# A change to a kernel

A Trainium2 kernel in Tile for eight cores. Each change is traced through the code before it is run; then its result is given, and at the end why.

## The inputs

From the reference program:

~~~python
kernel_name = 'mk_prb_d2_jaxref_r4_7aa8d6'
~~~

The reference program's inputs, by name, type and shape, before any split over the cores:

~~~text
L0_attn_x: bfloat16 [2, 2048, 256]
L0_attn_w_qkv: bfloat16 [256, 768]
L0_attn_w_out: bfloat16 [256, 256]
L0_ffn_w1: bfloat16 [1024, 256]
L0_ffn_b1: bfloat16 [1024]
L0_ffn_w2: bfloat16 [256, 1024]
L0_ffn_b2: bfloat16 [256]
L1_attn_time_mix_k: bfloat16 [256]
L1_attn_time_mix_v: bfloat16 [256]
L1_attn_time_mix_r: bfloat16 [256]
L1_attn_W_k: bfloat16 [256, 256]
L1_attn_W_v: bfloat16 [256, 256]
L1_attn_W_r: bfloat16 [256, 256]
L1_attn_W_o: bfloat16 [256, 256]
L1_attn_time_decay: bfloat16 [256]
L1_attn_time_first: bfloat16 [256]
L1_ffn_router: bfloat16 [256, 8]
L1_ffn_experts_gate: bfloat16 [8, 256, 128]
L1_ffn_experts_up: bfloat16 [8, 256, 128]
L1_ffn_experts_down: bfloat16 [8, 128, 256]
L1_ffn_shared_gate: bfloat16 [256, 256]
L1_ffn_shared_up: bfloat16 [256, 256]
L1_ffn_shared_down: bfloat16 [256, 256]
~~~

## The kernel

This version passes the check below. Parts that the changes do not touch are left out, as marked.

~~~python
import numpy as np
import ml_dtypes
import concourse.bass as bass
import concourse.tile as tile
from concourse import mybir
F32 = mybir.dt.float32
BF = mybir.dt.bfloat16
I32 = mybir.dt.int32
ALU = mybir.AluOpType
ACTF = mybir.ActivationFunctionType
P = 128
NCH = 4
CH = 512
BLK = 128
HB = BLK + 1
SL = 130
GROUPS = [list(range(8))]
NEG = -1.0e30
ONES = float(np.array([1.0, 1.0], ml_dtypes.bfloat16).view(np.float32)[0])
def input_shard_spec():
    return {"L0_attn_x": ("core_a", None, None)}
def _tables():
    T, D = 2048, 16
    inv = 1.0 / (10000.0 ** (np.arange(0, D, 2, dtype=np.float32) / np.float32(D)))
    fr = np.outer(np.arange(T, dtype=np.float32), inv.astype(np.float32)).astype(np.float32)
    cos, sin = np.cos(fr).T, np.sin(fr).T
    c16 = np.repeat(cos, 2, axis=0)
    s16 = np.repeat(sin, 2, axis=0).copy()
    s16[0::2] *= -1.0
    tq = np.tile(np.concatenate([c16, s16], 0), (4, 1))
    tc_ = np.tile(c16, (8, 1))
    ts_ = np.tile(s16, (8, 1))
    return [np.ascontiguousarray(a).astype(ml_dtypes.bfloat16) for a in (tq, tc_, ts_)]
class CountedPE:
    def __init__(self, eng):
        self.eng, self.cols = eng, 0.0
    def matmul(self, out, lhsT, rhs, **kw):
        part = lhsT.partition_size() / 128.0 if out.partition_size() > 32 else 0.25
        self.cols += part * out.free_size()
        return self.eng.matmul(out, lhsT=lhsT, rhs=rhs, **kw)
    def transpose(self, out, src, ident):
        self.cols += out.free_size()
        return self.eng.transpose(out, src, ident)
def kernel(tc, ins, outs):
    nc = tc.nc
    out = outs[0]
    V, S, G, SY = nc.vector, nc.scalar, nc.gpsimd, nc.sync
    PE = CountedPE(nc.tensor)
# ... lines 49 to 62 left out
    with ctx:
        cp = ctx.enter_context(tc.sbuf_pool(name="const", bufs=1))
        wk = ctx.enter_context(tc.sbuf_pool(name="work", bufs=2))
        pp = ctx.enter_context(tc.sbuf_pool(name="probs", bufs=5))
        ps_s = ctx.enter_context(tc.psum_pool(name="ps_s", bufs=2))
        ps_pv = ctx.enter_context(tc.psum_pool(name="ps_pv", bufs=1))
        ps_mm = ctx.enter_context(tc.psum_pool(name="ps_mm", bufs=3))
        def mm_tile():
            return ps_mm.tile([P, 512], F32, name="mm")
        def tr_tile():
            t = ps_mm.tile([P, 1024], BF, name="trp", tag="mm")
            return t
        ET = mybir.EngineType
        ctx.enter_context(tc.manual_schedule(engines={ET.PE, ET.Activation, ET.DVE, ET.Pool, ET.SP}))
        def after(inst, dep):
            tc.add_manual_dep(inst.ins if hasattr(inst, "ins") else inst, (dep.ins if hasattr(dep, "ins") else dep).name,
                              mybir.DependencyInfo(mybir.DependencyClass.Sync, mybir.DependencyReason.DATA), reason="order")
        xo = cp.tile([P, 4, 256], BF, name="xo")
        for c in range(4):
            (SY if c == 0 else G).dma_start(out=xo[:, c, :], in_=x[bass.ds(j * BLK + CH * c, BLK), :])
        cst = cp.tile([P, 3 * P], BF, name="cst")
        SY.dma_start(out=cst[:], in_=cst_d[:, :])
        ident, causal, onesm = cst[:, 0:P], cst[:, P:2 * P], cst[:, 2 * P:3 * P]
        wqkv = ins["L0_attn_w_qkv"]
        wraw = cp.tile([P, 2, 3, 64], BF, name="wraw")
        for s in range(3):
            S.dma_start(out=wraw[:, :, s, :], in_=wqkv.rearrange("(k p) c -> p k c", p=P)[:, :, bass.ds(j * 64 + 256 * s, 64)])
        tq = cp.tile([P, 2048], BF, name="tq")
        tcos = cp.tile([P, 2048], BF, name="tcos")
        tsin = cp.tile([P, 2048], BF, name="tsin")
        def rope_load(c):
            for d, t in ((tq_d, tq), (tc_d, tcos), (ts_d, tsin)):
                SY.dma_start(out=t[:, CH * c:CH * (c + 1)], in_=d[:, CH * c:CH * (c + 1)])
        rope_load(0)
        w1n = cp.tile([P, 8, 256], BF, name="w1n")
        def mid_loads(dep):
            after(SY.dma_start(out=w1n[:], in_=ins["L0_ffn_w1"].rearrange("(n p) d -> p n d", p=P)), dep)
            rope_load(1)
        w2n = cp.tile([P, 2, 1024], BF, name="w2n")
        xh = cp.tile([4, 256], BF, name="xh")
        hm = cp.tile([P, 4], F32, name="hm")
        vecb = cp.tile([P, 24], BF, name="vecb")
        vec = cp.tile([P, 24], F32, name="vec")
        wn = cp.tile([P, 4, 2, 256], BF, name="wn")
        wout = cp.tile([P, 4, 256], BF, name="wout")
        gate = cp.tile([P, 2, 8, P], BF, name="gate")
        up = cp.tile([P, 2, 8, P], BF, name="up")
        down = cp.tile([P, 8, 256], BF, name="down")
        sgu = cp.tile([P, 2, 2, 256], BF, name="sgu")
        sdown = cp.tile([P, 2, 256], BF, name="sdown")
        rout = cp.tile([P, 2, 8], BF, name="rout")
        rout32 = cp.tile([P, 2, 8], F32, name="rout32")
# ... lines 115 to 117 left out
        def mid2_loads(dep):
            after(SY.dma_start(out=w2n[:], in_=ins["L0_ffn_w2"].rearrange("(n p) d -> p n d", p=P)), dep)
            SY.dma_start(out=vecb[:, 0:8], in_=ins["L0_ffn_b1"].rearrange("(n p) -> p n", p=P))
            for i, n in enumerate(("L0_ffn_b2", "L1_attn_time_mix_k", "L1_attn_time_mix_v", "L1_attn_time_mix_r",
                                   "L1_attn_time_decay", "L1_attn_time_first")):
                SY.dma_start(out=vecb[:, 8 + 2 * i:10 + 2 * i], in_=ins[n].rearrange("(n p) -> p n", p=P))
            for i, n in enumerate(("W_k", "W_v", "W_r", "W_o")):
                SY.dma_start(out=wn[:, i, :, :], in_=ins["L1_attn_" + n].rearrange("(n p) d -> p n d", p=P))
            SY.dma_start(out=xh[0:1, :], in_=x[bass.ds((j * BLK + 2047) % 2048, 1), :])
            for c in range(1, 4):
                SY.dma_start(out=xh[c:c + 1, :], in_=x[bass.ds(j * BLK + (CH * c - 1), 1), :])
            for hh in range(4):
                SY.dma_start(out=wout[32 * hh:32 * hh + 16, :, :],
                             in_=ins["L0_attn_w_out"].rearrange("(g r) c -> r g c", r=64)[16 * hh:16 * hh + 16, :, :])
            rope_load(2)
        def late_loads(dep):
            after(SY.dma_start(out=hm[:], in_=hm_d[bass.ds(pid, 1), :, :].rearrange("a p f -> (a p) f")), dep)
            SY.dma_start(out=rout[:], in_=ins["L1_ffn_router"].rearrange("(k p) e -> p k e", p=P))
            for t, n in ((gate, "experts_gate"), (up, "experts_up")):
                for k in range(2):
                    SY.dma_start(out=t[:, k, :, :], in_=ins["L1_ffn_" + n][:, k * P:(k + 1) * P, :].rearrange("e p d -> p e d"))
            SY.dma_start(out=down[:], in_=ins["L1_ffn_experts_down"].rearrange("e p d -> p e d"))
            for i, n in enumerate(("shared_gate", "shared_up")):
                SY.dma_start(out=sgu[:, i, :, :], in_=ins["L1_ffn_" + n].rearrange("(k p) d -> p k d", p=P))
            SY.dma_start(out=sdown[:], in_=ins["L1_ffn_shared_down"].rearrange("(k p) d -> p k d", p=P))
            rope_load(3)
        def rsqrt(vin, shape, pool, nm):
            y = pool.tile(shape, F32, name=nm + "y")
            V.tensor_scalar(y[:], vin, 1e-5, None, op0=ALU.add)
            G.tensor_tensor(y[:], y[:], neg_half[:], op=ALU.pow)
            return y
        wqk = cp.tile([P, 2, 3, 4, 32], BF, name="wqk")
        def wqk_prep():
            for k in range(2):
                q4 = wraw[:, k, 0, :].rearrange("p (h d) -> p h d", d=16)
                k4 = wraw[:, k, 1, :].rearrange("p (h d) -> p h d", d=16)
                for dst, lo, src, sw in ((0, 0, q4, 0), (0, 16, q4, 1), (1, 0, k4, 0), (1, 16, k4, 0), (2, 0, k4, 1), (2, 16, k4, 1)):
                    o = wqk[:, k, dst, :, lo:lo + 16]
                    if sw:
                        G.tensor_copy(o[:, :, 0:16:2], src[:, :, 1:16:2])
                        V.tensor_copy(o[:, :, 1:16:2], src[:, :, 0:16:2])
                    else:
                        (V if lo == 0 else G).tensor_copy(o, src)
        qT = cp.tile([P, 2048], BF, name="qT")
        kTz = [cp.tile([P, 2048], BF, name=f"kT{i}") for i in range(2)]
        half_mask = cp.tile([P, 2], F32, name="half_mask")
        head_ones = cp.tile([P, 4], BF, name="head_ones")
        nrm = cp.tile([P, 4], F32, name="nrm")
        obuf = cp.tile([P, 4 * CH], BF, name="obuf")
        vv = cp.tile([P, 16, 4, 32], BF, name="vv")
        xs = [cp.tile([P, 2, P], BF, name=f"xs{c}") for c in range(4)]
        xg = [cp.tile([P, 8, 2, P], BF, name=f"xg{c}") for c in range(4)]
        xlast = cp.tile([P, 40, 2], BF, name="xlast")
        eps = cp.tile([P, 1], F32, name="eps")
        V.memset(eps[:], 1e-5)
        neg_half = cp.tile([P, 2], F32, name="neg_half")
        V.memset(neg_half[:], -0.5)
        def ownln(c0, c1, between=None):
            n_ = c1 - c0
            st = wk.tile([P, n_, 6], F32, name=f"st{c0}", bufs=1)
            mv = wk.tile([P, n_, 2], F32, name=f"mv{c0}", bufs=1)
# ... lines 179 to 182 left out
            rs = wk.tile([P, n_], F32, name=f"rs{c0}", bufs=1)
# ... lines 184 to 187 left out
            xn = wk.tile([P, n_, 256], BF, name=f"xn{c0}", bufs=1)
            for n in range(n_):
                V.tensor_scalar(xn[:, n, :], xo[:, c0 + n, :], mv[:, n, 0:1], rs[:, n:n + 1], op0=ALU.subtract, op1=ALU.mult)
            for n in range(n_):
                tp = tr_tile()
                for m in range(2):
                    PE.transpose(tp[:, m * P:(m + 1) * P], xn[:, n, m * P:(m + 1) * P], ident)
                last = S.copy(xs[c0 + n][:], tp[:, 0:256].rearrange("p (m t) -> p m t", m=2))
            return last
        def xgather(c):
            with tc.collective(replica_groups=GROUPS, shared_outs=[xg[c][:]], sems=1) as cc:
                (sem,) = cc.sems
                inc = cc.remote_dma_broadcast_einops(xg[c][:], xs[c][:], remote_sem=sem, repeat="R p k t -> S p R k t")
                cc.wait_inc(sem, inc, acquire=[xg[c][:]])
        def xlast_copy(c):
            return G.tensor_copy(xlast[:, 8 + 8 * c:16 + 8 * c, :], xg[c][:, :, :, P - 1])
        def prep(c):
            tcols = slice(CH * c, CH * (c + 1))
            def xr(k):
                return xg[c][:, bass.ds(grp * 4, 4), k, :]
            def proj(w):
                pt = mm_tile()
                for k in range(2):
                    PE.matmul(pt[:], lhsT=wqk[:, k, w, :, :].rearrange("p h d -> p (h d)"), rhs=xr(k), start=(k == 0), stop=(k == 1))
                return pt
            V.tensor_tensor(qT[:, tcols], proj(0)[:], tq[:, tcols], op=ALU.mult)
            sqq = wk.tile([P, 2, CH], BF, name="sqq", bufs=1)
            G.tensor_tensor(sqq[:, 0, :], qT[:, tcols], qT[:, tcols], op=ALU.mult)
            yield 1
            ka = wk.tile([P, CH], BF, name="ka", bufs=1)
            V.tensor_tensor(ka[:], proj(1)[:], tcos[:, tcols], op=ALU.mult)
            yield 1
            kb = wk.tile([P, CH], BF, name="kb", bufs=1)
            V.tensor_tensor(kb[:], proj(2)[:], tsin[:, tcols], op=ALU.mult)
            V.tensor_tensor(ka[:], ka[:], kb[:], op=ALU.add)
            G.tensor_tensor(sqq[:, 1, :], ka[:], ka[:], op=ALU.mult)
            for i in range(2):
                V.tensor_scalar(kTz[i][:, tcols], ka[:], half_mask[:, i:i + 1], None, op0=ALU.mult)
            yield 1
            pv = mm_tile()
            for n in range(4):
                for k in range(2):
                    PE.matmul(pv[:, n * 64:(n + 1) * 64], lhsT=xg[c][:, bass.ds(grp * 4 + n, 1), k, :].rearrange("p a t -> p (a t)"), rhs=wraw[:, k, 2, :],
                              start=(k == 0), stop=(k == 1))
            V.tensor_copy(vv[:, 4 * c:4 * c + 4, :, 0:16], pv[:, 0:256].rearrange("p (n h d) -> p n h d", n=4, h=4))
            yield 1
            for i in range(2):
                for n in range(4):
                    PE.matmul(pv[:, 256 + 16 * i + 4 * n:260 + 16 * i + 4 * n], lhsT=sqq[:, i, n * P:(n + 1) * P], rhs=head_ones[:],
                              start=True, stop=True, skip_group_check=True)
            V.tensor_reduce(nrm[:, c:c + 1], pv[:, 256:288], axis=mybir.AxisListType.X, op=ALU.max)
            yield 1
        osend = [cp.tile([P, 8, SL], BF, name=f"osend{i}") for i in range(2)]
        ohalo = cp.tile([P, 1], BF, name="ohalo")
        V.memset(ohalo[:], 0.0)
        recvs = [cp.tile([P, 8, SL], BF, name=f"recv{i}") for i in range(3)]
        pvts = {}
        def qk(c, kb, hp):
            r = kb - 4 * c
            qs = 128 * r if r > 0 else 0
            n = 512 - qs
            sc = ps_s.tile([P, 2, 512], F32, name="sc")
            for h2 in range(2):
                rows = slice(64 * h2, 64 * h2 + 64)
                PE.matmul(sc[:, h2, 0:n], lhsT=kTz[hp][rows, kb * P:(kb + 1) * P],
                          rhs=qT[rows, CH * c + qs:CH * (c + 1)], start=True, stop=(r < 0), skip_group_check=True)
            if r >= 0:
                for h2 in range(2):
                    PE.matmul(sc[:, h2, 0:P], lhsT=ident, rhs=causal, start=False, stop=True, skip_group_check=True)
            pr = pp.tile([P, 2, 512], BF, name="pr")
            S.activation(pr[:, :, 0:n], sc[:, :, 0:n], ACTF.Exp, scale=0.25)
            return pr
        def pv_mm(c, kb, prs):
            r = kb - 4 * c
            qs = 128 * r if r > 0 else 0
            n = 512 - qs
            if kb == 0:
                pvts[c] = ps_pv.tile([P, 512], F32, name="pvt")
            pvt = pvts[c]
            for hp in range(2):
                for h2 in range(2):
                    h = hp + 2 * h2
                    PE.matmul(pvt[32 * h:32 * h + 32, qs:512], lhsT=vv[:, kb, h, :], rhs=prs[hp][:, h2, 0:n],
                              start=(kb == 0), stop=(kb == 4 * c + 3), skip_group_check=True)
        safe = {}
        def normalise(pvt, dst):
            ot = wk.tile([P, 16, 32], F32, name="ot", bufs=1)
            V.transpose(ot[:].rearrange("p b r -> p (b r)"), pvt[:])
            rc = wk.tile([P, 16], F32, name="rc")
            V.reciprocal(rc[:], ot[:, :, 16])
            yield 1
            V.tensor_tensor(on[:, :, 0:16], ot[:, :, 0:16], rc[:].unsqueeze(2).to_broadcast([P, 16, 16]), op=ALU.mult)
            V.transpose(dst, on[:].rearrange("p b r -> p (b r)"))
        def norm(c):
            slot = CH * (c % 2)
            yield from normalise(pvts[c], obuf[:, slot:slot + CH])
            yield 1
            os_ = osend[c % 2]
            own = os_[:, bass.ds(grp * 4, 4), :]
            off = slot if c < 2 else safe["flag"] * (2 * CH) + slot
            ob = obuf[:, slot:slot + CH] if c < 2 else obuf[:, bass.ds(off, CH)]
            V.tensor_copy(own[:, :, 1:HB], ob.rearrange("p (s t) -> p s t", s=4))
            V.tensor_copy(own[:, 1:4, 0:1], ob.rearrange("p (s t) -> p s t", s=4)[:, 0:3, P - 1:P])
            V.tensor_copy(own[:, 0:1, 0:1], ohalo[:].unsqueeze(1))
            V.tensor_copy(ohalo[:], obuf[:, slot + 511:slot + 512] if c < 2 else obuf[:, bass.ds(off + 511, 1)])
            rv = recvs[c % 3]
            with tc.collective(replica_groups=GROUPS, shared_outs=[rv[:]], sems=1) as cc:
                (sem,) = cc.sems
                inc = cc.remote_dma_broadcast_einops(rv[:], os_[:], remote_sem=sem, rearrange="R p S t -> S p R t")
                cc.wait_inc(sem, inc, acquire=[rv[:]])
            yield 1
        def guard_flag():
            ind = wk.tile([P, 1], BF, name="ind", bufs=1)
            mx = wk.tile([P, 1], F32, name="gmx", bufs=1)
            V.tensor_reduce(mx[:], nrm[:], axis=mybir.AxisListType.X, op=ALU.max)
            V.tensor_scalar(ind[:], mx[:], 240.0, None, op0=ALU.is_gt)
            pt = mm_tile()
            PE.matmul(pt[0:1, 0:1], lhsT=ind[:], rhs=head_sum[:], start=True, stop=True)
            fl = wk.tile([1, 1], I32, name="fl", bufs=1)
            V.tensor_scalar(fl[:], pt[0:1, 0:1], 1.0, None, op0=ALU.min)
            safe["flag"] = nc.values_load(fl[0:1, 0:1], engines=[ET.PE, ET.Activation, ET.DVE, ET.Pool, ET.SP], min_val=0, max_val=1)
        def safe_attention():
            pr = xg[0][:].rearrange("p a k t -> p (a k t)")
            prT = xg[1][:].rearrange("p a k t -> p (a k) t")
            for c in range(4):
                pvt = ps_pv.tile([P, 512], F32, name="pvt")
                for qb in range(4):
                    g = 4 * c + qb
                    nk = g + 1
                    for h in range(4):
                        hp, rows = h % 2, slice(64 * (h // 2), 64 * (h // 2) + 64)
                        tiles = []
                        for s in range((nk + 3) // 4):
                            if s % 2 == 0:
                                tiles.append(ps_s.tile([P, 2, 512], F32, name="sc"))
                            n = min(512, nk * P - 512 * s)
                            last = s == (nk - 1) // 4
                            PE.matmul(tiles[-1][:, s % 2, 0:n], lhsT=qT[rows, g * P:(g + 1) * P], rhs=kTz[hp][rows, 512 * s:512 * s + n],
                                      start=True, stop=not last, skip_group_check=True)
                            if last:
                                PE.matmul(tiles[-1][:, s % 2, n - P:n], lhsT=causal, rhs=ident, start=False, stop=True, skip_group_check=True)
                        m = wk.tile([P, 4], F32, name="rowmax")
                        flat = []
                        for i, t in enumerate(tiles):
                            flat.append(t[:].rearrange("p b n -> p (b n)")[:, 0:min(1024, nk * P - 1024 * i)])
                            V.tensor_reduce(m[:, i:i + 1], flat[-1], axis=mybir.AxisListType.X, op=ALU.max)
                        if len(tiles) == 2:
                            V.tensor_tensor(m[:, 0:1], m[:, 0:1], m[:, 1:2], op=ALU.max)
                        V.tensor_scalar(m[:, 2:3], m[:, 0:1], -0.25, None, op0=ALU.mult)
                        for i, f in enumerate(flat):
                            S.activation(pr[:, 1024 * i:1024 * i + f.free_size()], f, ACTF.Exp, scale=0.25, bias=m[:, 2:3])
                        for b0 in range(0, nk, 8):
                            tp = tr_tile()
                            nb = min(8, nk - b0)
                            for b in range(nb):
                                PE.transpose(tp[:, b * P:(b + 1) * P], pr[:, (b0 + b) * P:(b0 + b + 1) * P], ident)
                            V.tensor_copy(prT[:, b0:b0 + nb, :].rearrange("p a t -> p (a t)"), tp[:, 0:nb * P])
                        for kb in range(nk):
                            PE.matmul(pvt[32 * h:32 * h + 32, qb * P:(qb + 1) * P], lhsT=vv[:, kb, h, :], rhs=prT[:, kb, :],
                                      start=(kb == 0), stop=(kb == nk - 1), skip_group_check=True)
                for _ in normalise(pvt, obuf[:, CH * c:CH * (c + 1)]):
                    pass
        def guard():
            with tc.If(safe["flag"] > 0):
                safe_attention()
        w1T = cp.tile([P, 2, 1024], BF, name="w1T")
        w2T = cp.tile([P, 8, 256], BF, name="w2T")
        hg = wk.tile([P, 8, 2, 2 * HB], BF, name="hg", bufs=1)
        al1 = cp.tile([P, 8], F32, name="al1")
        wAB = cp.tile([P, 3, 2, 2, 256], BF, name="wAB")
        woT = cp.tile([P, 2, 256], BF, name="woT")
        woc = cp.tile([P, 4, 256], BF, name="woc")
        fb = cp.tile([P, 2, 4, HB], F32, name="fb")
        fbc = cp.tile([P, 2, 4, HB], F32, name="fbc")
        wdec_rep = cp.tile([P, 2, P], F32, name="wdec_rep")
        w128 = cp.tile([P, 2, 4], F32, name="w128")
        wcum = cp.tile([P, 2, P], F32, name="wcum")
        uwc = cp.tile([P, 8], F32, name="uwc")
        on = cp.tile([P, 16, 32], BF, name="on")
        al2 = cp.tile([P, 2], F32, name="al2")
        om = cp.tile([P, 6], F32, name="om")
        rsum = cp.tile([P, 4], F32, name="rsum")
        fbb = cp.tile([P, 2, 4, HB], BF, name="fbb")
        def memsets():
# ... lines 372 to 376 left out
            G.memset(xlast[:, 0:8, :], 0.0)
            G.memset(head_ones[:], 0.0)
            for h in range(4):
                G.memset(head_ones[32 * h:32 * h + 32, h:h + 1], 1.0)
            for i in range(2):
                for h in range(4):
                    G.memset(half_mask[32 * h:32 * h + 32, i:i + 1], float(h % 2 == i))
            G.memset(on[:, :, 16:32], 0.0)
        def memsets2():
            dep = G.memset(zz[:], 0.0)
            G.memset(pcar[:], NEG)
            G.memset(qcar[:], 0.0)
            for i in range(2):
                G.memset(qls[i][:, :, 0:1], 0.0)
                G.memset(qas[i][:, :, 0:1], 1.0)
            return dep
        sg1, sg2 = hg[:].rearrange("p m h t -> p (m h t)")[:, 0:2048].rearrange("p (n d) -> p n d", n=8), w2n
        def abs_mean(dst, src, n, step, size):
            for i in range(0, n, step):
                V.tensor_reduce(dst[:, i:i + step], src[:, i:i + step, :], axis=mybir.AxisListType.X, op=ALU.add, apply_absolute_value=True)
                yield 1
            G.tensor_scalar(dst[:], dst[:], 1.0 / size, None, op0=ALU.mult)
        def wprep():
            for m in range(2):
                tp = tr_tile()
                for n in range(8):
                    PE.transpose(tp[:, n * P:(n + 1) * P], sg1[:, n, m * P:(m + 1) * P], ident)
                V.tensor_copy(w1T[:, m, :], tp[:])
                yield 1
            yield from abs_mean(al2, w2n, 2, 1, 1024)
            S.activation(sg2[:], w2n[:], ACTF.Sign)
            yield 1
            for n in range(2):
                tp = tr_tile()
                for kk in range(8):
                    PE.transpose(tp[:, kk * P:(kk + 1) * P], sg2[:, n, kk * P:(kk + 1) * P], ident)
                V.tensor_copy(w2T[:, :, n * P:(n + 1) * P], tp[:].rearrange("p (k d) -> p k d", k=8))
                yield 1
        def wprep2():
            consts()
            yield 1
            for i in range(4):
                tp = tr_tile()
                for m in range(2):
                    for n in range(2):
                        PE.transpose(tp[:, m * 256 + n * P:m * 256 + (n + 1) * P], wn[:, i, n, m * P:(m + 1) * P], ident)
                for m in range(2):
                    src = tp[:, m * 256:(m + 1) * 256]
                    if i == 3:
                        V.tensor_scalar(woT[:, m, :], src, 0.5 / (1.0 + 1e-9), None, op0=ALU.mult)
                    else:
                        V.tensor_scalar(wAB[:, i, 0, m, :], src, mixv[i][:, m:m + 1], None, op0=ALU.mult)
                        V.tensor_scalar(wAB[:, i, 1, m, :], src, om[:, 2 * i + m:2 * i + m + 1], None, op0=ALU.mult)
                yield 1
            for g in range(0, 4, 2):
                V.tensor_reduce(rsum[:, g:g + 2], wout[:, g:g + 2, :], axis=mybir.AxisListType.X, op=ALU.add)
                yield 1
            V.tensor_scalar(rsum[:], rsum[:], 1.0 / 256, None, op0=ALU.mult)
            for g in range(4):
                V.tensor_scalar(woc[:, g, :], wout[:, g, :], rsum[:, g:g + 1], None, op0=ALU.subtract)
            for m in range(2):
                V.tensor_tensor_scan(wcum[:, m, :], wdec_rep[:, m, :], zz[:], 0.0, op0=ALU.add, op1=ALU.add)
            G.tensor_copy(rout32[:], rout[:])
            G.tensor_scalar(sdown[:], sdown[:], 0.5, None, op0=ALU.mult)
            yield 1
        def consts():
            G.tensor_copy(vec[:, 0:20], vecb[:, 0:20])
            for m in range(2):
                G.tensor_scalar(wdec_rep[:, m, :], zz[:], wdec[:, m:m + 1], None, op0=ALU.add)
            G.tensor_scalar(w128[:], wdec_rep[:, :, 0:4], 128.0, None, op0=ALU.mult)
            uw = wk.tile([P, 2], F32, name="uw", bufs=1)
            G.tensor_tensor(uw[:], wdec, ufirst, op=ALU.add)
            G.tensor_scalar(uwc[:, 0:2], uw[:], 30.0, None, op0=ALU.add)
            G.tensor_scalar(uwc[:, 2:4], uw[:], -30.0, None, op0=ALU.add)
            G.tensor_scalar(uwc[:, 4:6], uw[:], -0.5, None, op0=ALU.mult)
            G.tensor_scalar(uwc[:, 6:8], wdec, -1.0, None, op0=ALU.mult)
            G.tensor_scalar(om[:], vec[:, 10:16], -1.0, 1.0, op0=ALU.mult, op1=ALU.add)
        def ffn_in():
            for c in range(4):
                G.tensor_copy(xno[:, :, c, 1:HB], xs[c][:])
                G.tensor_copy(xno[:, :, c, 0:1], xlast[:, bass.ds(grp * 4 + (j + 3) % 4 + (j + 3) // 4 * 8 + 8 * c, 1), :].rearrange("p a k -> p k a"))
            yield 1
            for m in range(2):
                tp = tr_tile()
                for c in range(4):
                    PE.transpose(tp[:, c * P:(c + 1) * P], xo[:, c, m * P:(m + 1) * P], ident)
                PE.transpose(tp[:, 512:516], xh[:, m * P:(m + 1) * P], ident[0:4, 0:4])
                V.tensor_copy(xoT[:, m, :, 1:HB], tp[:, 0:512].rearrange("p (c t) -> p c t", c=4))
                V.tensor_copy(xoT[:, m, :, 0:1], tp[:, 512:516].unsqueeze(2))
                yield 1
        xno = wk.tile([P, 2, 4, HB], BF, name="xno", bufs=1)
        xoT = wk.tile([P, 2, 4, HB], BF, name="xoT", bufs=1)
        def ffn_hidden(m):
            if True:
                ph = ps_s.tile([P, 2, 512], F32, name="sc")
                for half in range(2):
                    for k in range(2):
                        PE.matmul(ph[:, half, 0:2 * HB], lhsT=w1T[:, k, m * P:(m + 1) * P],
                                  rhs=xno[:, k, 2 * half:2 * half + 2, :].rearrange("p c t -> p (c t)"), start=(k == 0), stop=(k == 1))
                S.activation(hg[:, m, :, :], ph[:, :, 0:2 * HB], ACTF.Gelu, bias=b1[:, m:m + 1], scale=al1[:, m:m + 1])
        def ffn_out():
            for half in range(2):
                for n in range(2):
                    pf = mm_tile()
                    for k in range(8):
                        PE.matmul(pf[:, 0:2 * HB], lhsT=w2T[:, k, n * P:(n + 1) * P], rhs=hg[:, k, half, :], start=(k == 0), stop=(k == 7))
                    V.scalar_tensor_tensor(fb[:, n, 2 * half:2 * half + 2, :].rearrange("p c t -> p (c t)"), pf[:, 0:2 * HB], al2[:, n:n + 1],
                                           xoT[:, n, 2 * half:2 * half + 2, :].rearrange("p c t -> p (c t)"), op0=ALU.mult, op1=ALU.add)
                    V.tensor_scalar(fbb[:, n, 2 * half:2 * half + 2, :].rearrange("p c t -> p (c t)"), fb[:, n, 2 * half:2 * half + 2, :].rearrange("p c t -> p (c t)"),
                                    b2[:, n:n + 1], None, op0=ALU.add)
                    yield 1
                pm = mm_tile()
                for n in range(2):
                    PE.matmul(pm[:, 0:2 * HB], lhsT=onesm, rhs=fbb[:, n, 2 * half:2 * half + 2, :].rearrange("p c t -> p (c t)"), start=(n == 0), stop=(n == 1))
                for n in range(2):
                    V.scalar_tensor_tensor(fbc[:, n, 2 * half:2 * half + 2, :].rearrange("p c t -> p (c t)"),
                                           fb[:, n, 2 * half:2 * half + 2, :].rearrange("p c t -> p (c t)"), b2[:, n:n + 1], pm[:, 0:2 * HB],
                                           op0=ALU.add, op1=ALU.subtract)
                yield 1
        pcar = cp.tile([P, 2, 1], F32, name="pcar")
        qcar = cp.tile([P, 2, 1], F32, name="qcar")
        zz = cp.tile([P, P], F32, name="zz")
        qls = [cp.tile([P, 2, P + 1], F32, name=f"ql{i}") for i in range(2)]
        qas = [cp.tile([P, 2, P + 1], F32, name=f"qa{i}") for i in range(2)]
        def exchange(src, shape, nm):
            dst = wk.tile([P, 8] + shape, F32, name=nm)
            with tc.collective(replica_groups=GROUPS, shared_outs=[dst[:]], sems=1) as cc:
                (sem,) = cc.sems
                inc = cc.remote_dma_broadcast_einops(dst[:], src[:], remote_sem=sem, repeat="R p f -> S p R f")
                cc.wait_inc(sem, inc, acquire=[dst[:]])
            return dst
        def piece(c):
# ... lines 509 to 511 left out
            E = V if tail else G
            def mm_tile():
                return ps_s.tile([P, 2, 512], F32, name="sc")[:, 0, :] if tail else ps_mm.tile([P, 512], F32, name="mm")[:]
# ... lines 515 to 519 left out
            xc = wk.tile([P, 2, HB], F32, name="xc")
            V.tensor_tensor(xc[:], pa.rearrange("p (n t) -> p n t", n=2)[:, :, 0:HB], fbc[:, :, c, :], op=ALU.add)
            sq = wk.tile([P, 2, HB], BF, name="sq")
# ... lines 523 to 530 left out
            rsh = wk.tile([P, 2], BF, name="rsh")
# ... lines 532 to 538 left out
            xb = wk.tile([P, 2, HB], BF, name="xn1b")
# ... lines 540 to 544 left out
            xnf = wk.tile([P, 2, P], F32, name="xn1f")
# ... lines 546 to 548 left out
            for i in range(3):
# ... lines 550 to 561 left out
                if i == 1:
                    kv = wk.tile([P, 2, 2, P], F32, name="kv")
                    V.tensor_copy(kv[:].rearrange("p a e t -> p (a e t)"), pkv)
                    kk, v_ = kv[:, 0], kv[:, 1]
                    pl = wk.tile([P, 2, P + 1], F32, name="pl")
                    for m in range(2):
                        V.tensor_tensor_scan(pl[:, m, 1:], wdec_rep[:, m, :], kk[:, m, :], NEG, op0=ALU.add, op1=ALU.max)
                    pe_ = wk.tile([P, 2], F32, name="pend")
# ... lines 570 to 574 left out
            rt = wk.tile([P, 2, P], F32, name="rt")
            S.activation(rt[:], pr3[:, 0:256].rearrange("p (e t) -> p e t", e=2), ACTF.Tanh, scale=0.5)
            lg = wk.tile([P, 8], F32, name="lg")
            V.tensor_copy(lg[:], pr3[:, 256:264])
            kw = wk.tile([P, 2, P], F32, name="kw", bufs=1)
            for m in range(2):
                V.tensor_scalar(kw[:, m, :], kk[:, m, :], uwc[:, 6 + m:7 + m], None, op0=ALU.add)
            acts = wk.tile([P, 10, P], BF, name="acts")
            def gu(g, which):
                units = list(range(4 * g, min(4 * g + 4, 10)))
                pt = mm_tile()
                for ui, u in enumerate(units):
                    for k in range(2):
                        lt = (gate, up)[which][:, k, u, :] if u < 8 else sgu[:, which, k, (u - 8) * P:(u - 7) * P]
                        PE.matmul(pt[:, ui * P:(ui + 1) * P], lhsT=lt, rhs=xb[:, k, 1:HB], start=(k == 0), stop=(k == 1))
                return pt
            def gate_act(g, pg):
                w = 512 if g < 2 else 256
                th = wk.tile([P, 512], BF, name="th")
                S.activation(th[:, 0:w], pg[:, 0:w], ACTF.Tanh, scale=0.5)
                s1 = wk.tile([P, 512], BF, name="s1")
                V.scalar_tensor_tensor(s1[:, 0:w], th[:, 0:w], 1.0, pg[:, 0:w], op0=ALU.add, op1=ALU.mult)
                return s1
            def up_act(g, s1, pu):
                w = 512 if g < 2 else 256
                units = list(range(4 * g, min(4 * g + 4, 10)))
                V.tensor_tensor(acts[:, units[0]:units[0] + len(units), :].rearrange("p e t -> p (e t)"), s1[:, 0:w], pu[:, 0:w], op=ALU.mult)
            yield 1
            t8 = wk.tile([P, 8], F32, name="t8")
            V.max(t8[:], lg[:])
            nm = wk.tile([P, 1], F32, name="nm")
# ... lines 606 to 608 left out
            ex = wk.tile([P, 8], F32, name="ex")
            sm = wk.tile([P, 1], F32, name="sm")
# ... lines 611 to 614 left out
            chain = wk.tile([P, 2, 5], F32, name="pchain")
# ... lines 616 to 621 left out
            d2 = wk.tile([P, 2, P], F32, name="d2", bufs=1)
            V.tensor_tensor(d2[:], pl[:, :, 0:P], kw[:], op=ALU.subtract)
            ee = wk.tile([P, 3, 2, P], F32, name="ee")
# ... lines 625 to 639 left out
            snv = wk.tile([P, 2, P], F32, name="snv", bufs=1)
# ... lines 641 to 644 left out
            qe = wk.tile([P, 4], F32, name="qe")
# ... lines 646 to 653 left out
            gg = wk.tile([P, 2, P], F32, name="gg")
            E.tensor_tensor(gg[:], ql[:, :, 0:P], v_, op=ALU.subtract)
            if tail:
                V.scalar_tensor_tensor(gg[:], th1, 1.0, gg[:], op0=ALU.add, op1=ALU.mult)
                V.scalar_tensor_tensor(gg[:], gg[:], 0.5, v_, op0=ALU.mult, op1=ALU.add)
                V.scalar_tensor_tensor(gg[:], rt[:], 1.0, gg[:], op0=ALU.add, op1=ALU.mult)
            else:
                G.tensor_scalar(th1, th1, 1.0, 0.5, op0=ALU.add, op1=ALU.mult)
                G.tensor_scalar(rt[:], rt[:], 1.0, None, op0=ALU.add)
# ... lines 663 to 668 left out
            cf = wk.tile([P, 8], F32, name="cf")
            V.scalar_tensor_tensor(cf[:], lg[:], t8[:, 1:2], ex[:], op0=ALU.is_ge, op1=ALU.mult)
            cfb = wk.tile([P, 8], BF, name="cfb")
            V.tensor_scalar(cfb[:], cf[:], sm[:], 0.5, op0=ALU.mult, op1=ALU.mult)
            hh = wk.tile([P, 2, P], F32, name="hh")
            if tail:
                V.scalar_tensor_tensor(hh[:], th1, 1.0, qa[:, :, 0:P], op0=ALU.add, op1=ALU.mult)
                V.scalar_tensor_tensor(hh[:], rt[:], 1.0, hh[:], op0=ALU.add, op1=ALU.mult)
            else:
                G.tensor_tensor(hh[:], th1, qa[:, :, 0:P], op=ALU.mult)
                G.tensor_tensor(hh[:], hh[:], rt[:], op=ALU.mult)
# ... lines 680 to 682 left out
            for hf in range(2):
                pc = mm_tile()
                for e4 in range(4):
                    e = hf * 4 + e4
                    PE.matmul(pc[:, e4 * P:(e4 + 1) * P], lhsT=cfb[:, e:e + 1].to_broadcast([P, P]), rhs=ident, start=True, stop=True)
                V.tensor_tensor(acts[:, 4 * hf:4 * hf + 4, :].rearrange("p e t -> p (e t)"), acts[:, 4 * hf:4 * hf + 4, :].rearrange("p e t -> p (e t)"), pc, op=ALU.mult)
                if hf == 0:
                    up_act(2, s1, pu)
                yield (1, "Q") if hf else 1
            qch = wk.tile([P, 2, 5], F32, name="qch")
            V.tensor_copy(qch[:, :, 0:1], qcar[:])
            for m in range(2):
                V.tensor_tensor_scan(qch[:, m, 1:5], qall[:, bass.ds(grp * 4, 4), m], qall[:, bass.ds(grp * 4, 4), 2 + m], qch[:, m, 0:1],
                                     op0=ALU.mult, op1=ALU.add)
            qi = wk.tile([P, 2, 1], F32, name="qi")
            V.tensor_scalar(qi[:], qch[:, :, bass.ds(j, 1)], 0.5 if tail else 1.0, None, op0=ALU.mult)
            y = wk.tile([P, 2, P], BF, name="y")
            for m in range(2):
# ... lines 701 to 703 left out
            yield 1
            po = mm_tile()
            for r in range(4):
                PE.matmul(po[:, 0:256], lhsT=own[r][:, 1:HB], rhs=wout[:, r, :], start=(r == 0), stop=False, skip_group_check=True)
            for k in range(2):
                PE.matmul(po[:, k * P:(k + 1) * P], lhsT=fbb[:, k, c, 1:HB], rhs=ident, start=False, stop=False, skip_group_check=True)
            yield 1
            for e in range(8):
                PE.matmul(po[:, 0:256], lhsT=acts[:, e, :], rhs=down[:, e, :], start=False, stop=False, skip_group_check=True)
                if e == 3:
                    yield 1
            yield 1
            for k in range(2):
                PE.matmul(po[:, 0:256], lhsT=acts[:, 8 + k, :], rhs=sdown[:, k, :], start=False, stop=False, skip_group_check=True)
            for k in range(2):
                PE.matmul(po[:, 0:256], lhsT=y[:, k, :], rhs=woT[:, k, :], start=False, stop=(k == 1), skip_group_check=True)
            fo = wk.tile([P, 256], BF, name="fo")
            V.tensor_copy(fo[:], po[:, 0:256])
            fall = wk.tile([P, 8, 256], BF, name="fall", bufs=1)
            with tc.collective(replica_groups=GROUPS, shared_outs=[fall[:]], sems=1) as cc:
                (sem,) = cc.sems
                inc = cc.remote_dma_broadcast_einops(fall[:], fo[:], remote_sem=sem, repeat="R p f -> S p R f")
                cc.wait_inc(sem, inc, acquire=[fall[:]])
            marks[c].add("E")
            for b in range(2):
                SY.dma_start(out=out[b, CH * c:CH * (c + 1), :].rearrange("(r p) f -> p r f", p=P), in_=fall[:, 4 * b:4 * b + 4, :])
            yield 1
        def run(*gens):
            for g in gens:
                for _ in g:
                    pass
        head_sum = cp.tile([P, 1], BF, name="head_sum")
        V.memset(head_sum[:], 1.0)
        wz = cp.tile([P, 512], BF, name="wz")
        V.memset(wz[:], 0.0)
        pwz = ps_pv.tile([P, 512], F32, name="pvt")
        def warm(n):
            for _ in range(n):
                PE.matmul(pwz[:], lhsT=wz[:, 0:P], rhs=wz[:], start=True, stop=True, skip_group_check=True)
# ... lines 743 to 746 left out
        xgather(0)
        warm(9)
        ownln(1, 4, wqk_prep)
        xgather(1)
        mid2_loads(memsets2())
        S.activation(sg1, w1n[:], ACTF.Sign)
        run(prep(0))
        HALF = 1.0
        marks = [set() for _ in range(4)]
        pcs = []
        clock = [0.0]
        active = []
        class Filler:
            def __init__(self, gen, chunk=None, after=None):
                self.gen, self.chunk, self.at, self.need, self.done, self.after = gen, chunk, clock[0], None, False, after
            def ready(self):
                if self.after is not None:
                    if not self.after.done:
                        return False
                    self.after, self.at = None, clock[0] + 3.0
                if self.at > clock[0] + 1e-6:
                    return False
                if self.chunk is not None and self.chunk >= 2 and "E" not in marks[self.chunk - 2]:
                    return False
                return self.need is None or self.chunk == 0 or self.need in marks[self.chunk - 1]
            def step(self):
                try:
                    d = next(self.gen)
                    d, self.need = d if isinstance(d, tuple) else (d, None)
                    self.at = clock[0] + d
                except StopIteration:
                    self.done = True
                    if self in active:
                        active.remove(self)
        def add(gen, chunk=None, after=None, front=False):
            f = Filler(gen, chunk, after)
            active.insert(0, f) if front else active.append(f)
            return f
        def pump(n=1):
            got = 0
            while got < n:
                for f in active:
                    if f.ready():
                        f.step()
                        if not f.done:
                            got += 1
                        break
                else:
                    return got
            return got
        def drain(fillers):
            for f in fillers:
                while not f.done:
                    f.step()
        def keep_busy():
            PE.cols = min(PE.cols - 850, 300)
            while PE.cols < -100.0:
                n = min(512, int(-PE.cols) // 64 * 64 + 64)
                PE.matmul(ps_mm.tile([P, 512], F32, name="mm")[:, 0:n], lhsT=wz[:, 0:P], rhs=wz[:, 0:n], start=True, stop=True, skip_group_check=True)
        prev = None
        must = {}
        for c in range(4):
            if c == 0:
                must[0] = add(prep(1))
                fal = add(abs_mean(al1, w1n, 8, 4, 256))
                fw = add(wprep())
            elif c == 1:
                fi = add(ffn_in())
                fi.at = clock[0] + 4.0
                w2 = add(wprep2())
                must[1] = add(prep(2))
                must[1].at = clock[0] + 4.0
                must[2] = add(prep(3))
                must[2].at = clock[0] + 6.0
            for kb in range(4 * c + 4):
                if (c, kb) == (1, 4):
                    drain([fal, fi, fw])
                    for m in range(8):
                        ffn_hidden(m)
                        clock[0] += HALF
                        pump(1)
                    fo_ = add(ffn_out(), front=True)
                prs = [qk(c, kb, 0)]
                clock[0] += HALF
                pump(1)
                keep_busy()
                prs.append(qk(c, kb, 1))
                if prev is not None:
                    pv_mm(*prev)
                    if prev[0] != c:
                        if c == 1:
                            xgather(2)
                            xgather(3)
                        nf = add(norm(c - 1), front=True)
                        nf.step()
                        if c == 1:
                            nf.step()
                            active.remove(nf)
                            nf0 = nf
                        if c == 2:
                            guard_flag()
                            nf.step()
                            guard()
                            drain([nf0, nf, fo_])
                            pcs.append(add(piece(0), 0))
                        if c >= 2:
                            pcs.append(add(piece(c - 1), c - 1, nf))
                if (c, kb) == (1, 1):
                    for i in range(4):
                        dep = xlast_copy(i)
                    late_loads(dep)
                prev = (c, kb, prs)
                clock[0] += HALF
                pump(2)
                keep_busy()
            if c in must:
                drain([must[c]])
            if c == 1:
                drain([w2, must[2]])
        pv_mm(*prev)
        run(norm(3))
        while "E" not in marks[1]:
            clock[0] += HALF
            pump(1)
        pcs.append(add(piece(3), 3, front=True))
        while active:
            clock[0] += HALF
            pump(1)
~~~

## The check

Each version is built for the chip and then run in the instruction-level simulator with its race detector on. The run must end, and the outputs must be finite and agree with the reference within bounds. A version can fail by a data race, a semaphore race, a deadlock, NaN or inf, wrong values, a read of memory that it has not written, or a refusal by the build. The simulator fills memory that was never written with NaN and refuses most reads of bytes that still belong to an earlier tile. Tile gives a tile its slot at its first write; tiles of one tag take their slots in the order in which the code first writes them, while other ready work may be reordered; a deadlock over slots is found when the kernel is built.

## Change 1, to the kernel above

~~~diff
--- before.py
+++ after.py
@@ -163,7 +163,7 @@
         half_mask = cp.tile([P, 2], F32, name="half_mask")
         head_ones = cp.tile([P, 4], BF, name="head_ones")
         nrm = cp.tile([P, 4], F32, name="nrm")
-        obuf = cp.tile([P, 4 * CH], BF, name="obuf")
+        obuf = cp.tile([P, 3 * CH], BF, name="obuf")
         vv = cp.tile([P, 16, 4, 32], BF, name="vv")
         xs = [cp.tile([P, 2, P], BF, name=f"xs{c}") for c in range(4)]
         xg = [cp.tile([P, 8, 2, P], BF, name=f"xg{c}") for c in range(4)]
@@ -211,8 +211,6 @@
                     PE.matmul(pt[:], lhsT=wqk[:, k, w, :, :].rearrange("p h d -> p (h d)"), rhs=xr(k), start=(k == 0), stop=(k == 1))
                 return pt
             V.tensor_tensor(qT[:, tcols], proj(0)[:], tq[:, tcols], op=ALU.mult)
-            sqq = wk.tile([P, 2, CH], BF, name="sqq", bufs=1)
-            G.tensor_tensor(sqq[:, 0, :], qT[:, tcols], qT[:, tcols], op=ALU.mult)
             yield 1
             ka = wk.tile([P, CH], BF, name="ka", bufs=1)
             V.tensor_tensor(ka[:], proj(1)[:], tcos[:, tcols], op=ALU.mult)
@@ -220,7 +218,6 @@
             kb = wk.tile([P, CH], BF, name="kb", bufs=1)
             V.tensor_tensor(kb[:], proj(2)[:], tsin[:, tcols], op=ALU.mult)
             V.tensor_tensor(ka[:], ka[:], kb[:], op=ALU.add)
-            G.tensor_tensor(sqq[:, 1, :], ka[:], ka[:], op=ALU.mult)
             for i in range(2):
                 V.tensor_scalar(kTz[i][:, tcols], ka[:], half_mask[:, i:i + 1], None, op0=ALU.mult)
             yield 1
@@ -231,11 +228,16 @@
                               start=(k == 0), stop=(k == 1))
             V.tensor_copy(vv[:, 4 * c:4 * c + 4, :, 0:16], pv[:, 0:256].rearrange("p (n h d) -> p n h d", n=4, h=4))
             yield 1
+            sqq = wk.tile([P, 2, CH], BF, name="sqq", bufs=1)
+            V.tensor_tensor(sqq[:, 0, :], qT[:, tcols], qT[:, tcols], op=ALU.mult)
+            V.tensor_tensor(sqq[:, 1, :], ka[:], ka[:], op=ALU.mult)
+            yield 1
+            pv = mm_tile()
             for i in range(2):
                 for n in range(4):
-                    PE.matmul(pv[:, 256 + 16 * i + 4 * n:260 + 16 * i + 4 * n], lhsT=sqq[:, i, n * P:(n + 1) * P], rhs=head_ones[:],
+                    PE.matmul(pv[:, 16 * i + 4 * n:16 * i + 4 * n + 4], lhsT=sqq[:, i, n * P:(n + 1) * P], rhs=head_ones[:],
                               start=True, stop=True, skip_group_check=True)
-            V.tensor_reduce(nrm[:, c:c + 1], pv[:, 256:288], axis=mybir.AxisListType.X, op=ALU.max)
+            V.tensor_reduce(nrm[:, c:c + 1], pv[:, 0:32], axis=mybir.AxisListType.X, op=ALU.max)
             yield 1
         osend = [cp.tile([P, 8, SL], BF, name=f"osend{i}") for i in range(2)]
         ohalo = cp.tile([P, 1], BF, name="ohalo")
@@ -284,33 +286,33 @@
             yield 1
             os_ = osend[c % 2]
             own = os_[:, bass.ds(grp * 4, 4), :]
-            off = slot if c < 2 else safe["flag"] * (2 * CH) + slot
-            ob = obuf[:, slot:slot + CH] if c < 2 else obuf[:, bass.ds(off, CH)]
+            off = safe[c // 2] * CH + slot if c % 2 else slot
+            ob = obuf[:, bass.ds(off, CH)] if c % 2 else obuf[:, slot:slot + CH]
             V.tensor_copy(own[:, :, 1:HB], ob.rearrange("p (s t) -> p s t", s=4))
             V.tensor_copy(own[:, 1:4, 0:1], ob.rearrange("p (s t) -> p s t", s=4)[:, 0:3, P - 1:P])
             V.tensor_copy(own[:, 0:1, 0:1], ohalo[:].unsqueeze(1))
-            V.tensor_copy(ohalo[:], obuf[:, slot + 511:slot + 512] if c < 2 else obuf[:, bass.ds(off + 511, 1)])
+            V.tensor_copy(ohalo[:], obuf[:, bass.ds(off + 511, 1)] if c % 2 else obuf[:, slot + 511:slot + 512])
             rv = recvs[c % 3]
             with tc.collective(replica_groups=GROUPS, shared_outs=[rv[:]], sems=1) as cc:
                 (sem,) = cc.sems
                 inc = cc.remote_dma_broadcast_einops(rv[:], os_[:], remote_sem=sem, rearrange="R p S t -> S p R t")
                 cc.wait_inc(sem, inc, acquire=[rv[:]])
             yield 1
-        def guard_flag():
-            ind = wk.tile([P, 1], BF, name="ind", bufs=1)
-            mx = wk.tile([P, 1], F32, name="gmx", bufs=1)
-            V.tensor_reduce(mx[:], nrm[:], axis=mybir.AxisListType.X, op=ALU.max)
+        def guard_flag(pair):
+            ind = wk.tile([P, 1], BF, name="ind")
+            mx = wk.tile([P, 1], F32, name="gmx")
+            V.tensor_reduce(mx[:], nrm[:, 0:2 * pair + 2], axis=mybir.AxisListType.X, op=ALU.max)
             V.tensor_scalar(ind[:], mx[:], 240.0, None, op0=ALU.is_gt)
             pt = mm_tile()
             PE.matmul(pt[0:1, 0:1], lhsT=ind[:], rhs=head_sum[:], start=True, stop=True)
-            fl = wk.tile([1, 1], I32, name="fl", bufs=1)
+            fl = wk.tile([1, 1], I32, name="fl")
             V.tensor_scalar(fl[:], pt[0:1, 0:1], 1.0, None, op0=ALU.min)
-            safe["flag"] = nc.values_load(fl[0:1, 0:1], engines=[ET.PE, ET.Activation, ET.DVE, ET.Pool, ET.SP], min_val=0, max_val=1)
-        def safe_attention():
+            safe[pair] = nc.values_load(fl[0:1, 0:1], engines=[ET.PE, ET.Activation, ET.DVE], min_val=0, max_val=1)
+        def safe_attention(pair):
             pr = xg[0][:].rearrange("p a k t -> p (a k t)")
             prT = xg[1][:].rearrange("p a k t -> p (a k) t")
-            for c in range(4):
-                pvt = ps_pv.tile([P, 512], F32, name="pvt")
+            for c in (2 * pair, 2 * pair + 1):
+                pvt = ps_mm.tile([P, 512], F32, name="mm")
                 for qb in range(4):
                     g = 4 * c + qb
                     nk = g + 1
@@ -345,11 +347,11 @@
                         for kb in range(nk):
                             PE.matmul(pvt[32 * h:32 * h + 32, qb * P:(qb + 1) * P], lhsT=vv[:, kb, h, :], rhs=prT[:, kb, :],
                                       start=(kb == 0), stop=(kb == nk - 1), skip_group_check=True)
-                for _ in normalise(pvt, obuf[:, CH * c:CH * (c + 1)]):
+                for _ in normalise(pvt, obuf[:, 2 * CH:3 * CH] if c % 2 else obuf[:, 0:CH]):
                     pass
-        def guard():
-            with tc.If(safe["flag"] > 0):
-                safe_attention()
+        def guard(pair):
+            with tc.If(safe[pair] > 0, preferred_fallthrough_block=False):
+                safe_attention(pair)
         w1T = cp.tile([P, 2, 1024], BF, name="w1T")
         w2T = cp.tile([P, 8, 256], BF, name="w2T")
         hg = wk.tile([P, 8, 2, 2 * HB], BF, name="hg", bufs=1)
@@ -750,7 +752,9 @@
         xgather(1)
         mid2_loads(memsets2())
         S.activation(sg1, w1n[:], ACTF.Sign)
-        run(prep(0))
+        p0 = prep(0)
+        for _ in range(4):
+            next(p0)
         HALF = 1.0
         marks = [set() for _ in range(4)]
         pcs = []
@@ -804,28 +808,33 @@
                 n = min(512, int(-PE.cols) // 64 * 64 + 64)
                 PE.matmul(ps_mm.tile([P, 512], F32, name="mm")[:, 0:n], lhsT=wz[:, 0:P], rhs=wz[:, 0:n], start=True, stop=True, skip_group_check=True)
         prev = None
-        must = {}
         for c in range(4):
             if c == 0:
-                must[0] = add(prep(1))
+                pf, p1 = add(p0), add(prep(1))
                 fal = add(abs_mean(al1, w1n, 8, 4, 256))
                 fw = add(wprep())
+                must = [pf, p1]
             elif c == 1:
                 fi = add(ffn_in())
                 fi.at = clock[0] + 4.0
                 w2 = add(wprep2())
-                must[1] = add(prep(2))
-                must[1].at = clock[0] + 4.0
-                must[2] = add(prep(3))
-                must[2].at = clock[0] + 6.0
+                must = [add(prep(2)), w2]
+                must[0].at = clock[0] + 4.0
+            elif c == 2:
+                must = [add(prep(3))]
+            else:
+                must = []
             for kb in range(4 * c + 4):
                 if (c, kb) == (1, 4):
                     drain([fal, fi, fw])
+                    guard(0)
+                    active.insert(0, nf)
                     for m in range(8):
                         ffn_hidden(m)
                         clock[0] += HALF
                         pump(1)
                     fo_ = add(ffn_out(), front=True)
+                    pcs.append(add(piece(0), 0, fo_))
                 prs = [qk(c, kb, 0)]
                 clock[0] += HALF
                 pump(1)
@@ -842,13 +851,10 @@
                         if c == 1:
                             nf.step()
                             active.remove(nf)
-                            nf0 = nf
-                        if c == 2:
-                            guard_flag()
+                            guard_flag(0)
+                        if c == 3:
                             nf.step()
-                            guard()
-                            drain([nf0, nf, fo_])
-                            pcs.append(add(piece(0), 0))
+                            guard(1)
                         if c >= 2:
                             pcs.append(add(piece(c - 1), c - 1, nf))
                 if (c, kb) == (1, 1):
@@ -859,10 +865,9 @@
                 clock[0] += HALF
                 pump(2)
                 keep_busy()
-            if c in must:
-                drain([must[c]])
-            if c == 1:
-                drain([w2, must[2]])
+            drain(must)
+            if c == 2:
+                guard_flag(1)
         pv_mm(*prev)
         run(norm(3))
         while "E" not in marks[1]:
~~~

### Trace

1. The diff, in order.
 - `obuf` shrinks from 4*CH to 3*CH columns (2048 to 1536).
 - `prep`: both `sqq` squares move from G to V, into a later step after the `vv` copy. The norm matmuls get a second `mm` tile, columns 0:32 instead of 256:288.
 - `norm`: the register offset is used for odd c only, from `safe[c // 2]`.
 - `guard_flag`, `safe_attention` and `guard` take a pair. The flag is loaded on PE, Activation and DVE. `pvt` inside the guard moves from `ps_pv` to tag `mm` (3 slots).
 - Main program: `prep(0)` is run for four steps and its rest becomes a filler. `prep(3)` moves to c=2. `guard(0)` is at (1,4), `guard(1)` at c=3. `piece(0)` follows `fo_`. `drain([nf0, nf, fo_])` is gone.

2. `obuf` indices. For odd c, `slot` = 512 and `off = safe[c // 2] * CH + slot` is 512 or 1024. `bass.ds(off, CH)` ends at 1024 or 1536, and `off + 511` is at most 1535, inside 1536. The guard writes `obuf[:, 2 * CH:3 * CH] if c % 2 else obuf[:, 0:CH]`. Odd chunks therefore find the safe result at 1024, and even chunks find it over the ordinary one at 0. The indices agree.

3. Does each norm read `obuf` on the right side of its guard? `norm(0)` takes two steps at (1,0), the second writing `obuf[:, 0:512]`, and leaves `active`. `guard(0)` comes at (1,4), and only then does `active.insert(0, nf)` let step 3 read 0:512. `norm(1)` writes 512:1024 during c=2 and reads at 512 or 1024, after `guard(0)`. `norm(2)` takes two steps at c=3, then `guard(1)`, and reads later. `norm(3)` runs last and uses `safe[1]`. Its write at 512 follows the read by `norm(1)`, which sits at the front in c=2 and ends there. `ohalo` is passed on in the order 0, 1, 2, 3.

4. `nrm` and the flags. `guard_flag(0)` reduces `nrm[:, 0:2]`; `drain(must)` with `must = [pf, p1]` completes both columns at the end of c=0. `guard_flag(1)` reduces 0:4 after `prep(3)` is drained at the end of c=2. In the new tile, 16*i + 4*n with width 4 covers 0..31, exactly the columns that `pv[:, 0:32]` reduces. Every column read has been written.

5. `ka` and `sqq` have one slot each, and `prep(0)` now leaves the last read of `ka` for after the switch to a filler. Can `prep(1)` take `ka` first? At clock 1 `pf` steps and writes `sqq` from `ka`. At 2 `pf` issues the norm matmuls and `p1` takes its first step. `p1` reaches `ka` at 3 and `sqq` at 6. `prep(2)` is drained before `prep(3)` is created. No slot is wanted while its last reader is still unissued.

6. Operands. `sqq` on V is a two-input SBUF operation over all partitions, both inputs starting in partition 0, so the start quadrants agree as the Trainium skill's VectorE page asks. In the guard, `pvt` is fp32 [P, 512], 2 KiB, one bank. The four heads write quadrants 32*h. Within a quadrant, each `start` clears bits of groups that are already complete, and only bits, as the PSUM page says. The guard body uses PE, V and S only, which are the engines that get the flag. The dynamic reads in `norm` are all V. Whether `If` accepts `preferred_fallthrough_block` is not visible.

7. Does `piece(0)` start before `wprep2` has written `wAB`, `woT` and `woc`? By hand, c=0 covers clocks 1 to 8; `fw` gets its first step at 8. In c=1, `fw` steps at 9 to 14, and `w2` gets step 1 at 10, issuing `consts`. `fi` starts at 12, after the `xlast_copy` calls issued between 11 and 12. `w2` step 2 is at 16. At (1,4) the eight `ffn_hidden` rounds are clocks 17 to 24: `nf` step 3 at 17, `w2` steps 3 to 8 at 18 to 23, and `w2` ends at 24. Then `fo_` occupies 25 to 30 and ends at 31. `piece(0)` sees `after` done at 32, sets `at` = 35, and first steps at 36, after `norm(1)` ends. The removed drain covered `nf0` (done by 18), `nf` and `fo_` (done at 31). `piece(0)` therefore follows all its printed producers.

8. Scratch in the guards. `xg[0]` and `xg[1]` are overwritten by `pr` and `prT`. Their other readers, `prep(0)`, `prep(1)` and `xlast_copy(0)` and `(1)`, are all issued before (1,4). `prep(2)` and `prep(3)` read `xg[2]` and `xg[3]`. For pair 1, nk reaches 16, so `pr` needs 2048 columns, and 8*2*128 = 2048. The `sc` tiles of `qk` are consumed by their own Exp, leaving both slots for the guard. `ot` is free because `norm(2)` has done step 2.

9. Slots of `mm` in `guard(0)`. `pvt` holds one slot from its first matmul through `normalise`, and each `tp` needs another, so two must be obtainable. Active then are `w2` and `prep(2)`, which consume each `mm` tile in the step that writes it. `fal`, `fi` and `fw` are drained. `piece(0)` does not exist yet. All three slots come free.

10. Slots of `mm` in `guard(1)`, at clock 57. `piece(0)` has had about 22 clocks in which to step, and `piece(1)`, starting at 44 because `prep(3)` ends at 40 and its `at` becomes 43, has had about 7 steps. A non-tail piece draws on the same tag, and `po` is held across three yields. If two tiles were held there, the guard's `tp` would take the third, `pvt` would take it next, and the following `tp` would wait on a piece step issued only after the guard: a deadlock at build. Does that happen? The two pieces would each have to hold one. `piece(1)` is near its seventh step, past the early part whose lines (509 to 561) are partly left out. In the printed early part, `pa` is read by the `xc` add and `pkv` is copied into `kv`. If `piece(0)` has ended, only one piece is left. The printed lines do not show two held tiles; this stays the open risk.

11. Buffers reused across chunks. `recvs[c % 3]` is reused by `norm(3)` at the end; `piece(0)` now starts through `fo_` instead of through the old drain, and it has all of c=2 and c=3 in which to read `recvs[0]`. `osend[0]` is rewritten by `norm(2)` at c=3, long after the send of `norm(0)` at 17. The order of collectives is the same on every core, since none stands inside an `If`. `prep(3)` uses the tables of `rope_load(3)`, issued in `late_loads` at (1,1).

12. Weighing. No printed line yields a race, an unwritten read or a wrong index. `must` still forces every later `prep`, 1 to 3, before the chunk that needs it. The riskiest new access is the guard's `pvt` in tag `mm` at `guard(1)` while pieces are open. For pair 0 it closes with `drain([fal, fi, fw])` and no piece alive; for pair 1 it rests on at most one `mm` tile being open. The riskiest data access, `obuf[:, bass.ds(off, CH)]`, closes with `off = safe[c // 2] * CH + slot if c % 2 else slot`. The forecast is a pass, with a slot deadlock in `guard(1)` as the main alternative.

Verdict before the run: it passes the check (chance of passing: 66 in 100).

### Result

The version deadlocked.

~~~text
concourse.bass_interp.DeadlockException: Deadlock detected!
Tile trp_2168 (needed by I-2153, BassTileConditionalBlock from kernel.py::353) is waiting for a slot of tag 'mm' of pool 'ps_mm' (bufs=3); only 1 of that tag's slots is held (by mm_2098), but this control-flow block can't start until as many are free as its body uses.
If the tiles on a line above must be live at the same time, raise bufs= for their tag or give some of them another tag.
Core 0, ins I-3528, InstTensorCopy from kernel.py::291 deadlocked waiting for instruction I-2768, InstStreamTranspose from kernel.py::282 to complete in instruction I-3528
Core 0, ins I-3528, InstTensorCopy from kernel.py::291 deadlocked waiting for instruction I-2153, BassTileConditionalBlock from kernel.py::353 to start in instruction I-3528
Core 0, ins I-3529, InstTensorCopy from kernel.py::292 deadlocked waiting for instruction I-2768, InstStreamTranspose from kernel.py::282 to complete in instruction I-3529
Core 0, ins I-3529, InstTensorCopy from kernel.py::292 deadlocked waiting for instruction I-3528, InstTensorCopy from kernel.py::291 to complete in instruction I-3529
Core 0, ins I-3530, InstTensorCopy from kernel.py::293 deadlocked waiting for instruction I-3529, InstTensorCopy from kernel.py::292 to complete in instruction I-3530
Core 0, ins I-3530, InstTensorCopy from kernel.py::293 deadlocked waiting for instruction I-3528, InstTensorCopy from kernel.py::291 to complete in instruction I-3530
Core 0, ins I-3531, InstTensorCopy from kernel.py::294 deadlocked waiting for instruction I-2768, InstStreamTranspose from kernel.py::282 to complete in instruction I-3531
Core 0, ins I-3531, InstTensorCopy from kernel.py::294 deadlocked waiting for instruction I-3530, InstTensorCopy from kernel.py::293 to complete in instruction I-3531
Core 0, ins I-3534, InstRemoteDMABroadcastHostgenTriggerAnt from kernel.py::298 deadlocked waiting for instruction I-3529, InstTensorCopy from kernel.py::292 to complete in instruction I-3534
[cut]
~~~

## Trying a fix

The message says that the block I-2153 cannot start because its body's `mm` tiles need all three slots, and mm_2098 holds one. Counting tiles and instructions from I-2153 with nk = 9 puts the first `tp` at trp_2168 and chunk 2's last `V.transpose` at I-2768, so this is `guard(1)`; I-3528 is the `own` copy of `norm(2)`. The holder likely belongs to an open piece, whose readers are issued after the guard. Step 10 asked for two held tiles, but one suffices. Placing `guard(1)` amid pieces set this off. Its body must use no `mm` slot. Tag `sc` is free there, since both Exp calls are issued, and so is `pvt`, since `norm(2)` has read `pvts[2]`. In `guard(0)`, `pvts[1]` is live, so pair 0 keeps `mm`. The message is cut.

~~~diff
--- before.py
+++ after.py
@@ -313,5 +313,5 @@
             prT = xg[1][:].rearrange("p a k t -> p (a k) t")
             for c in (2 * pair, 2 * pair + 1):
-                pvt = ps_mm.tile([P, 512], F32, name="mm")
+                pvt = ps_pv.tile([P, 512], F32, name="pvt") if pair else mm_tile()
                 for qb in range(4):
                     g = 4 * c + qb
@@ -340,5 +340,5 @@
                             S.activation(pr[:, 1024 * i:1024 * i + f.free_size()], f, ACTF.Exp, scale=0.25, bias=m[:, 2:3])
                         for b0 in range(0, nk, 8):
-                            tp = tr_tile()
+                            tp = ps_s.tile([P, 2, 1024], BF, name="trs", tag="sc")[:, 0, :]
                             nb = min(8, nk - b0)
                             for b in range(nb):
~~~

`guard(1)` now asks for two `sc` slots and the one `pvt` slot, all of whose earlier readers stand before it, so an open piece cannot block it. Inside the body each `trs` follows the Exp calls that free the score tiles. The `trs` tile has the 4 KiB of `sc`, so PSUM stays at eight banks. The risk left is a fault in the later piece order that the deadlock hid; it weighs less than the exact count. Chance of passing: 75 in 100.

The patched version passed the check.

The pass confirms that taking the `mm` tiles out of the pair 1 body ends the deadlock; the patched version was not run on a chip. The two hunks were not tested apart, and mm_2098's owner stays a guess. "Its body must use no `mm` slot" is too strong: with one held, two were free. "So pair 0 keeps `mm`" holds for `pvt` alone: the second hunk moves `tp` to `sc` in both pairs. The patch cures the fault for the check. It gives up separate slots for `tp`, which now shares two with the scores. If the holder is a piece, stepping it to a `yield` at which it holds no open `mm` tile before `guard(1)` is another possible place; that was not run.

## Why change 1 failed

The rule comes from the message: a control-flow block starts only when as many slots of a tag are free as its whole body uses, so a held tile that leaves fewer free, and whose last reader comes after the block in code order and waits for it, stops both. Before the change the block also used `tr_tile()`, but `guard()` ran before any `piece` was added, so no piece could hold an `mm` tile across it.

On a chip. The build stops while the instructions are being ordered, so no program exists and nothing reaches a chip.

The trace in hindsight. Step 10 reached the right place and tag and left them as the open risk, but weighed that risk by a wrong rule. It assumed that slots inside the `If` are granted one by one: "If two tiles were held there". Step 12 repeats this as "at most one `mm` tile being open". Step 10's "The two pieces would each have to hold one" is false for the same reason.

The printed code showed the demand: `pvt` from `ps_mm`, and `for b0 in range(0, nk, 8)` with `tp = tr_tile()`, which runs twice for `nk` 9 to 16. It also showed a possible holder. By the trace's own count `piece(0)`, added by `pcs.append(add(piece(0), 0, fo_))`, has been stepping for some twenty clocks when `guard(1)` is reached, with `piece(1)` behind it, and `gu` returns its `mm_tile()` unread, for `gate_act` or `up_act` to read after a `yield`. Step 10 offered "If `piece(0)` has ended" without establishing it.

Step 9's "two must be obtainable" rests on the same assumption, though its finding that no piece exists at `guard(0)` stands. Step 11 does not bear on the fault. The patched version passed, so no second fault was hidden behind this one for the check.

To carry over. When a conditional block is moved to a point where suspended generators are live, count the slots of each tag that the tiles first written in its whole body use and require that many free at its start. A single tile of that tag held open across a yield can then stop the build.
